# A change to a kernel

A Trainium2 kernel in raw Bass. Each change is traced through the code before it is run; then its result is given, and at the end why.

## The inputs

From the reference program:

~~~python
kernel_name = 'mk_xattn_ffn_d1_seqx_r4_fa3e8d'
~~~

The reference program's inputs, by name, type and shape:

~~~text
x: float32 [8, 256, 512]
fside_S2_0: float32 [256]
ctx_2048: float32 [8, 256, 512]
L0_xattn_k: float32 [32, 512]
L0_ffn_gate_w: float32 [8, 512]
L0_ffn_shared_wg: float32 [704, 512]
L0_ffn_shared_wu: float32 [704, 512]
L0_ffn_shared_wd: float32 [512, 704]
L0_ffn_exp_wg: float32 [8, 352, 512]
L0_ffn_exp_wu: float32 [8, 352, 512]
L0_ffn_exp_wd: float32 [8, 512, 352]
~~~

## The kernel

This version passes the check below. Parts that the changes do not touch are left out, as marked.

~~~python
from contextlib import ExitStack
import concourse.bass as bass
from concourse import mybir
ALU = mybir.AluOpType
ACT = mybir.ActivationFunctionType
AX_X = mybir.AxisListType.X
F32 = mybir.dt.float32
F16 = mybir.dt.float16
I32 = mybir.dt.int32
U32 = mybir.dt.uint32
P = 128
B, S, L = 8, 256, 512
NH = 8
H = S // NH
LB = L // P
HG = 8
G = H // HG
RG = HG * NH
TG = B * RG
Q = TG // P
T = B * S
COLS = B * NH * NH
E = 8
FF = 352
FK = -(-FF // P)
SFF = 704
SM = -(-SFF // P)
HALF = SFF % P
SH_GU = LB * 2 * SFF
SH_W = SH_GU + SM * L
SH_PIECE = 1024
SH_PIECES = -(-SH_W // SH_PIECE)
EX_W = 2 * LB * FF + FK * L
EX_PARTS = 4
EX_PIECE = EX_W // EX_PARTS
TILES = 2 * T // P + E - 1
EROWS = T + P
TROWS = E * EROWS + P
RING = 4
EPS = 1e-5
ROUTE_SCALE = 2.5
WS = 256.0
SLOTS = -(-TILES // RING) * RING
# ... lines 44 to 48 left out
def xattn_moe(nc, x, ctx, ctx_hidden, skip, krev, gate_w, shared_w, expert_w, consts, table0, zeros, out):
# ... lines 50 to 54 left out
    pair_rows = nc.dram_tensor("pair_rows", [TROWS, 2 * L], F16).ap()
    table = nc.dram_tensor("pair_table", [TROWS, 2], I32).ap()
    with ExitStack() as stack:
        def sb(name, shape, dt):
            return stack.enter_context(nc.sbuf_tensor(name, shape, dt))
        def sem(name):
            return stack.enter_context(nc.semaphore(name))
# ... lines 62 to 85 left out
        experts = arena[:, :].bitcast(F16)
        x_tok = [sb(f"x_tok{i}", [P, Q, L], F32) for i in range(2)] + [x_tok2]
        normed = sb("normed", [P, Q, L], F32)
        mixT = sb("mixT", [P, LB * TG], F32)
        xf = sb("xf", [P, 2, LB, TG], F16)
        xfh, xfl = xf[:, 0], xf[:, 1]
        silu = sb("silu", [P, 512], F32)
        hm = sb("hm", [P, 512], F32)
        skipped = [hm, silu]
        hTh = sb("hTh", [P, SM, TG], F16)
        hTl = sb("hTl", [P, SM, TG], F16)
# ... lines 97 to 112 stand in the diff
        minus_half = con[:, 4 * P + 8:4 * P + 12]
        first_row = con[:, 4 * P + 12:4 * P + 20]
# ... lines 115 to 135 left out
        rank = sb("rank", [P, Q, E], F32)
# ... lines 137 to 147 left out
        pad_row = sb("pad_row", [P, E], I32)
        past, past_n = (mixT[0:1, EX_PIECE + i * SLOTS * E:EX_PIECE + (i + 1) * SLOTS * E]
                        .rearrange("p (t e) -> p t e", e=E) for i in range(2))
        t_start = mixT[0:1, EX_PIECE + 2 * SLOTS * E:EX_PIECE + 2 * SLOTS * E + SLOTS]
# ... lines 152 to 154 left out
        tile_w = sb("tile_w", [1, SLOTS], I32)
        tile_need = sb("tile_need", [1, SLOTS], I32)
# ... lines 157 to 171 stand in the diff
        ctx_in = [sem(f"ctx_in{g}") for g in range(G)]
        cT_in = [sem(f"cT_in{g}") for g in range(G)]
# ... lines 174 to 177 left out
        filt_ready = sem("filt_ready")
# ... lines 179 to 185 stand in the diff
        pads_sent = sem("pads_sent")
# ... lines 187 to 198 left out
        skip_ready = sem("skip_ready")
# ... lines 200 to 209 left out
        xf_ready = sem("xf_ready")
        xf_high = sem("xf_high")
        xf_low = sem("xf_low")
# ... lines 213 to 218 left out
        pair_ready = sem("pair_ready")
# ... lines 220 to 223 left out
        hl_ready = sem("hl_ready")
        down_ready = sem("down_ready")
        base_ready = sem("base_ready")
# ... lines 227 to 232 stand in the diff
        dve_step = sem("dve_step")
# ... lines 234 to 246 left out
        def turns_of(name, g):
# ... lines 248 to 250 left out
            elif name == "skip":
                for q in range(Q):
                    yield skip_done, Q * g + q + 1
# ... lines 254 to 268 stand in the diff
            return bank[6 + (n + k) % 2]
# ... lines 270 to 296 left out
        def down_bank(g, q):
            return bank[4 + (q if isinstance(g, int) and g == G - 1 else q % 2)]
        def half_tile(m):
# ... lines 300 to 309 stand in the diff
            def load_filter(s):
                if s > 0:
                    sp.wait_ge(filt_ready, s)
                sp.dma_start(filt_raw.rearrange("p (t l) -> p t l", t=2), filters[s]).then_inc(filt_in, 16)
            def load_rows(dst, src, done):
                for b2 in range(2):
                    sp.dma_start(dst[b2 * RG:(b2 + 1) * RG, :, :],
                                 src.rearrange("(q t) r l -> t r q l", t=2)[b2]).then_inc(done, 16)
            def load_context(g):
                sp.wait_ge(skip_done, Q * g)
                load_rows(ctx_tok, ctx_rows[g], ctx_in[g])
            def load_hidden(g):
                sp.dma_start(cT[g % 2], ctx_hidden[g]).then_inc(cT_in[g], 16)
# ... lines 323 to 326 left out
            def load_shared(i):
                if i >= DOWN_AT:
                    sp.dma_start(shared_raw(i), shared_w[:, (i - DOWN_AT) * SH_PIECE:(i - DOWN_AT + 1) * SH_PIECE]
                                 ).then_inc(shared_in[i], 16)
                    return
                for half in range(shared_loads(i)):
                    at = shared_w.offset + d_n + half * (SFF - HALF) + i * P
                    sp.dma_start(as_piece(shared_raw(i), i)[:, :, half, :],
# ... lines 335 to 347 stand in the diff
                    sp.wait_ge(gu_ready, SM * g)
                for q in range(Q):
                    sp.wait_ge(xf_low, Q * g + q + 1)
                    sp.dma_start(xf[:, :, :, q * P:(q + 1) * P].rearrange("p t a c -> p (t a) c"),
                                 kept[g][:, q].rearrange("p t l -> p (t l)"), transpose=True).then_inc(xf_in, 16)
# ... lines 353 to 360 left out
            sp.wait_ge(filt_stored, 16)
# ... lines 362 to 390 stand in the diff
                load_filter(s0 + 2)
                if g < G - 1:
                    sp.wait_ge(mix_done, HG * g)
# ... lines 394 to 400 stand in the diff
                    store(out_rows[g - 2], x_tok[(g - 2) % 3], base_stored)
                if g < G - 1:
# ... lines 403 to 409 stand in the diff
                    load_rows(x_tok[0], x_rows[3], x_in[3])
                for h in range(5, HG + 2):
                    if s0 + h < H:
                        load_filter(s0 + h)
            sp.wait_ge(rows_sent, 16 * 2 * Q * 2)
            load_piece(0, 0)
            load_piece(0, 1)
# ... lines 417 to 434 stand in the diff
                sp.dma_start(xg[slot], pair_rows[bass.ds(row_of(t), P), :], transpose=True).then_inc(rows_in[slot], 16)
            def load_ids(t, slot):
                sp.dma_start(ids[slot][:], table[bass.ds(row_of(t), P), :]).then_inc(ids_in[slot], 16)
# ... lines 438 to 452 stand in the diff
                if t >= RING + 2:
# ... lines 454 to 475 left out
        def _(pool):
# ... lines 477 to 489 left out
            def first_outer():
                v, c = heads(vT[0])[:, :, 0:NH], heads(cT[0])[:, :, 0:NH]
                pool.wait_ge(cT_in[0], 16)
                for q in range(Q):
# ... lines 494 to 496 left out
                    for b in range(pairs_of):
                        a = slice(pairs_of * q + b, None, B)
                        shape = [P, LB, NH, NH]
                        last = nc.gpsimd.tensor_tensor(to[:, :, b], v[:, a, None, :].to_broadcast(shape),
                                                       c[:, a, :, None].to_broadcast(shape), ALU.mult)
                    last.then_inc(kv_ready, 1)
            def low_parts(s):
                if s not in DVE_LOWS:
                    pool.wait_ge(kvh_ready, s + Q)
                    for lb in range(LB):
                        c = slice(lb * COLS, (lb + 1) * COLS)
                        nc.gpsimd.tensor_tensor(kvl[s % SPLITS][:, c], kv[s % 2][:, c], kvh[s % SPLITS][:, c],
                                                ALU.subtract).then_inc(kvl_by_pool, 1)
# ... lines 510 to 521 stand in the diff
                pool.wait_ge(pair_ready, g + 1)
                pool.wait_ge(xf_low, Q * (g + 1))
                for q in range(Q):
# ... lines 525 to 535 stand in the diff
                        nc.gpsimd.indirect_dma_start(out=table, out_offset=place(q, k), in_=pair[:, q, k, :],
                                                     in_offset=None).then_inc(pairs_stored, 16)
            def piece(i):
# ... lines 539 to 552 stand in the diff
                        pool.wait_ge(cT_in[g + 1], 16)
                    if s0 + h + 2 < H:
                        outer(s0 + h + 2)
                    if g == 0 and h == 2:
                        inverse_root(1)
                    elif h == 0 and g >= 2:
# ... lines 559 to 567 stand in the diff
                    pool.wait_ge(init_done, 48)
                else:
# ... lines 570 to 578 stand in the diff
                if other is not None:
# ... lines 580 to 584 left out
                pool.wait_ge(base_stored, 32 * G)
# ... lines 586 to 602 left out
        def _(pe):
# ... lines 604 to 617 left out
            def convolve(s, blocks=range(LB)):
# ... lines 619 to 621 left out
                for n in blocks:
# ... lines 623 to 626 left out
                    last = split_products(
# ... lines 628 to 630 left out
            def transpose_tile(dst, src, done):
                for lb in range(LB):
                    last = nc.tensor.transpose(dst[:, lb * P:(lb + 1) * P], src(lb), ident)
# ... lines 634 to 639 left out
            def skip_sum(g, q):
                t = take()
                pe.wait_ge(skip_ready, Q * g + q + 1)
                nc.tensor.matmul(t, block8, skipped[q % 2][:], start=True, stop=True).then_inc(skipsum_ready, 1)
            def mix_out(g, tiles=range(Q)):
                pe.wait_ge(mix_done, HG * (g + 1))
# ... lines 646 to 651 stand in the diff
                for q in range(Q):
                    last = split_products(
# ... lines 654 to 656 left out
                last.then_inc(logit_ready, 1)
            def ranks(g):
# ... lines 659 to 661 left out
                for k in range(Q):
                    last = nc.tensor.matmul(t[:, (k + 1) * E:(Q + 1) * E].rearrange("p (q e) -> p q e", e=E), ones16,
# ... lines 664 to 749 left out
            logits(G - 1)
# ... lines 751 to 757 stand in the diff
            gate_up(G - 1, 1, pairs_of_banks[1], 1)
# ... lines 759 to 767 left out
            def tile_gate_up(t, slot, n, w):
                pe.wait_ge(rows_in[slot], 16 * n)
                for half in range(2):
                    last = split_products(
# ... lines 772 to 776 left out
            def tile_hidden(t):
                pe.wait_ge(r_hm, t + 1)
                for k in range(FK):
                    c = min(k * P, FF - P)
                    last = nc.tensor.transpose(bank[3][:, k * P:(k + 1) * P], hm[:, c:c + P], ident)
                last.then_inc(r_hT, 1)
            def tile_down(t, w):
# ... lines 784 to 786 left out
                last = split_products(
                    bank[4],
                    lambda k: (hgh[:, k * P:(k + 1) * P], hgl[:, k * P:(k + 1) * P]),
# ... lines 790 to 795 stand in the diff
            down(G - 1, 3, first=SM // 2)
            following = weights_of(1), need_of(1)
            tile_hidden(0)
            for t in range(1, RING + 1):
                w, need = following
                pe.wait_ge(piece_l, need)
# ... lines 802 to 804 left out
                tile_down(t - 1, weights_of(t - 1))
# ... lines 806 to 812 stand in the diff
                    tile_gate_up(t, u % RING, j + u // RING + 1, weights_of(t))
# ... lines 814 to 821 left out
        def _(act):
# ... lines 823 to 843 left out
            def layer_norm(src, done):
                for q in range(Q):
                    nc.scalar.activation(normed[:, q, :], src[:, q, :], ACT.Identity, bias=shift[:, q:q + 1],
# ... lines 847 to 856 stand in the diff
                    act.wait_ge(mix_done, HG * (g - 1))
                for q in tiles:
                    act.wait_ge(tokT_ready, Q * g + q + 1)
                    nc.scalar.copy(vT[g % 2].rearrange("p (a t) -> p a t", a=LB)[:, :, q * P:(q + 1) * P],
                                   turn_bank("prep", g, q).rearrange("p (a t) -> p a t", a=LB)
                                   ).then_inc(tokT_done, 1)
# ... lines 863 to 878 stand in the diff
                nc.scalar.activation(score[:], turn_bank("xf", g, 0)[:, 0:Q * E].rearrange("p (q e) -> p q e", e=E),
                                     ACT.Sigmoid, scale=1 / WS).then_inc(score_ready, 1)
            def gated(g, m, gate=GATE):
                act.wait_ge(gu_ready, SM * g + m + 1)
                p = slice(0, HALF if half_tile(m) else P)
                nc.scalar.activation(silu[p, :], gate[p, :], ACT.Silu, scale=1 / WS).then_inc(silu_ready, 1)
# ... lines 885 to 905 stand in the diff
                nc.scalar.activation(shared_piece(i, d_h, gu_h), as_piece(raw, i), ACT.Copy, scale=WS)
                nc.scalar.activation(raw, raw, ACT.Copy, scale=WS).then_inc(piece_h, 1)
# ... lines 908 to 921 stand in the diff
                    if g == G - 1 and h == HG:
# ... lines 923 to 940 left out
                    elif h == 3:
# ... lines 942 to 967 stand in the diff
            def tile_out(t, slot, n):
# ... lines 969 to 974 left out
            def tile_hidden_high(t):
                act.wait_ge(r_hT, t + 1)
                nc.scalar.copy(hgh, bank[3][:, 0:FK * P]).then_inc(r_hh, 1)
            tile_silu(0)
            tile_hidden_high(0)
# ... lines 980 to 987 stand in the diff
                    expert(E - 1, *(first_half, second_half)[t - 1])
# ... lines 989 to 1000 left out
        def _(dve):
            steps = [0]
            def link(*ins):
                for i in ins:
                    i.then_inc(dve_step, 1)
                    steps[0] += 1
                dve.wait_ge(dve_step, steps[0])
# ... lines 1008 to 1027 left out
            def finish(s, h, g):
                products(s, h, g)
                total(s, h)
            def products(s, h, g, blocks=range(LB)):
                if s > 0:
                    dve.wait_ge(mix_done, s)
                for n in blocks:
                    dve.wait_ge(conv_ready, LB * s + n + 1)
                    c = heads(cT[g % 2])[:, n * B:(n + 1) * B, h * NH:(h + 1) * NH]
                    nc.vector.tensor_tensor(
                        prod[:, n * COLS:(n + 1) * COLS].rearrange("p (b j i) -> p b j i", i=NH, j=NH),
                        bank[n].rearrange("p (b j i) -> p b j i", i=NH, j=NH),
                        c[:, :, None, :].to_broadcast([P, B, NH, NH]), ALU.mult).then_inc(prod_done, 1)
            def total(s, h):
                dve.wait_ge(prod_done, LB * s + LB)
                nc.vector.tensor_reduce(heads(mixT)[:, :, h * NH:(h + 1) * NH],
                                        prod.rearrange("p (a j i) -> p a j i", i=NH, j=NH), AX_X, ALU.add
                                        ).then_inc(mix_done, 1)
# ... lines 1046 to 1052 left out
            def value_moments(g):
                dve.wait_ge(x_in[g], 32)
                moments(x_tok[g % 3])
            def values(g):
                dve.wait_ge(rstd_ready, (0 if g == 0 else 2 * g - 1) + 1)
                shift_by(v_shift_ready)
            def skip_product(g, q):
                if q >= 2:
                    dve.wait_ge(skipsum_ready, Q * g + q - 1)
                if g > 1:
                    dve.wait_ge(hl_ready, SM * (g - 2) + 4 + q // 2)
                dve.wait_ge(v_ready, Q * g + q + 1)
                dve.wait_ge(ctx_in[g], 32)
                nc.vector.scalar_tensor_tensor(out=skipped[q % 2][:], in0=ctx_tok[:, q, :], scalar=skip_col[:, g:g + 1],
                                               in1=normed[:, q, :], op0=ALU.mult, op1=ALU.mult).then_inc(skip_ready, 1)
            def skip_term(g, q):
                dve.wait_ge(skipsum_ready, Q * g + q + 1)
# ... lines 1070 to 1075 stand in the diff
                link(*[nc.vector.max_index(topi[:, q, :], top[:, q, :], score[:, q, :]) for q in range(Q)])
                link(nc.vector.tensor_copy(topf[:], topi[:, :, 0:2]))
# ... lines 1078 to 1085 left out
            def pairs(g):
                t = turn_bank("rank", g, 0)
                if g > 0:
                    dve.wait_ge(pairs_stored, 16 * 2 * Q * g)
                    dve.wait_ge(rows_sent, 16 * 2 * Q * g)
                dve.wait_ge(rank_ready, g + 1)
                link(nc.vector.tensor_tensor(rank[:], t[:, 0:Q * E].rearrange("p (q e) -> p q e", e=E),
                                             next_row[:, None, :].to_broadcast([P, Q, E]), ALU.add))
                nc.vector.tensor_tensor(next_row[:], next_row[:], t[:, Q * E:(Q + 1) * E], ALU.add
                                        ).then_inc(rank_used, 1)
                for k in range(2):
                    i = nc.vector.tensor_tensor(rankhot[:, :, k, :], onehot[:, :, k, :], rank[:], ALU.mult)
                    link(i)
                link(nc.vector.tensor_reduce(rowf[:], rankhot[:], AX_X, ALU.add))
                link(nc.vector.tensor_copy(row[:], rowf[:]),
                     nc.vector.tensor_scalar(pad_row[:], next_row[:], part_no, None, ALU.add),
                     nc.vector.tensor_scalar(tok_ids[:], row_base, float(RG * g), None, ALU.add),
                     nc.vector.tensor_tensor(wsum[:], top[:, :, 0], top[:, :, 1], ALU.add))
                link(nc.vector.tensor_scalar(wsum[:], wsum[:], 1e-20, None, ALU.add))
                link(nc.vector.reciprocal(winv[:], wsum[:]))
                link(nc.vector.tensor_tensor(wtop[:], top[:, :, 0:2], winv[:, :, None].to_broadcast([P, Q, 2]), ALU.mult))
                link(nc.vector.tensor_scalar(pair[:, :, :, 1].bitcast(F32), wtop[:], ROUTE_SCALE / WS, None, ALU.mult),
                     nc.vector.tensor_copy(pair[:, :, 0, 0], tok_ids[:]))
                nc.vector.tensor_copy(pair[:, :, 1, 0], tok_ids[:]).then_inc(pair_ready, 1)
            def tile_table():
# ... lines 1111 to 1124 left out
                link(nc.vector.tensor_tensor(t_row[:], t_row[:], t_start, ALU.subtract),
                     nc.vector.tensor_scalar(tile_w[:], t_exp[:], float(E - 1), float(2 * EX_W), ALU.min, ALU.mult))
# ... lines 1127 to 1133 stand in the diff
                link(nc.vector.tensor_tensor(t_start[:, follows], t_start[:, follows], t_exp[:, follows], ALU.subtract))
                link(nc.vector.tensor_scalar(tile_prev[:], t_start, 16.0, None, ALU.mult))
                nc.vector.tensor_scalar(tile_row[:], t_row[:], float(E * EROWS // P), float(P), ALU.min, ALU.mult
                                        ).then_inc(tiles_ready, 1)
            def gated(g, m, up=UP):
                dve.wait_ge(silu_ready, SM * g + m + 1)
# ... lines 1140 to 1150 left out
            def add_shared(g, q):
                dve.wait_ge(down_ready, Q * g + q + 1)
                r = x_tok[g % 3][:, q, :]
                nc.vector.scalar_tensor_tensor(out=r, in0=down_bank(g, q), scalar=1 / WS, in1=r, op0=ALU.mult,
                                               op1=ALU.add).then_inc(base_ready, 1)
            def mixed(g):
                for q in range(Q):
# ... lines 1158 to 1161 left out
                    nc.vector.scalar_tensor_tensor(out=r, in0=turn_bank("out", g, q), scalar=1 / WS, in1=r,
                                                   op0=ALU.mult, op1=ALU.add).then_inc(x1_done, 1)
                dve.wait_ge(x1_done, Q * (g + 1))
                moments(x_tok[g % 3])
            def mixed_shift(g):
                dve.wait_ge(rstd_ready, (2 * g + 2 if g < G - 1 else 2 * G - 1) + 1)
# ... lines 1168 to 1174 stand in the diff
            def expert(e, *parts):
                for c in parts or range(EX_PARTS):
                    expert_piece(e, c)
# ... lines 1178 to 1220 left out
            for g in range(1, G):
                s0 = g * HG
                low_parts(s0 + 1)
                products(s0, 0, g)
                mixed(g - 1)
# ... lines 1226 to 1235 stand in the diff
                if g == 1:
# ... lines 1237 to 1239 left out
                for h in range(3, HG):
                    if h > 3:
                        low_parts(s0 + h + 1)
                    if h == 4:
                        pairs(g - 1)
                    if g == 1 and h == 3:
                        products(s0 + 3, 3, g, range(LB - 1, LB))
# ... lines 1247 to 1252 stand in the diff
                        skip_term(g + 1, 2 * h - 2 * HG + 4)
                        skip_term(g + 1, 2 * h - 2 * HG + 5)
                    gated(g - 1, h - 2)
                    if g < G - 1 and HG - 3 <= h < HG - 1:
# ... lines 1257 to 1288 stand in the diff
                nc.vector.scalar_tensor_tensor(out=hm[:, 0:FF], in0=bank[1][:, 0:FF], scalar=1 / WS,
                                               in1=silu[:, 0:FF], op0=ALU.mult, op1=ALU.mult).then_inc(r_hm, 1)
            def tile_hidden_low(t):
                dve.wait_ge(r_hh, t + 1)
                nc.vector.tensor_tensor(hgl, bank[3][:, 0:FK * P], hgh, ALU.subtract).then_inc(r_hl, 1)
# ... lines 1294 to 1347 left out
    last = np.concatenate([np.zeros((E, L, FK * P - FF), ed.dtype), ed[:, :, whole:]], -1)
# ... lines 1349 to 1367 left out
~~~

## The check

Each version is built for the chip and then run in the instruction-level simulator with its race detector on. The run must end, and the outputs must be finite and agree with the reference within bounds. A version can fail by a data race, a semaphore race, a deadlock, NaN or inf, wrong values, a read of memory that it has not written, or a refusal by the build. The simulator fills memory that was never written with NaN and refuses most reads of bytes that still belong to an earlier tile.

## Change 1, to the kernel above

~~~diff
--- before.py
+++ after.py
@@ -97,16 +97,19 @@
         stages = sb("stages", [P, 2 * EX_PIECE], F32)
         stage = [stages[:, 0:EX_PIECE], stages[:, EX_PIECE:2 * EX_PIECE],
                  x_tok[1].rearrange("p q l -> p (q l)")[:, 0:EX_PIECE], mixT[:, 0:EX_PIECE]]
-        early = [e * EX_W + EX_W for e in range(3)]
+        early = {1: 3 * EX_W, 2: 4 * EX_W, 4: 5 * EX_W}
+        order = [0, 2, 1] + list(range(3, E))
         def raw_piece(e, c):
-            if isinstance(e, int) and 1 <= e <= 2:
+            if e in early:
                 return arena[:, early[e] + c * EX_PIECE:early[e] + (c + 1) * EX_PIECE]
             return stage[c]
+        def high_done(e, c):
+            return SH_PIECES + order.index(e) * EX_PARTS + c + 1
+        def low_count(e):
+            return EX_PARTS * (e if e > 1 else 1)
         kept = [b.bitcast(F16).rearrange("p (q t l) -> p q t l", q=Q, t=2)
                 for b in (stages[:, 0:Q * L], stages[:, 0:Q * L], ctx_tok.rearrange("p q l -> p (q l)"),
                           normed.rearrange("p q l -> p (q l)"))]
-        def feed(g, q):
-            return normed[:, q, :] if g < G - 1 else skipped[q % 2][:]
         con = sb("con", [P, CONST_W], F32)
         ident, block8, before, ones = (con[:, i * P:(i + 1) * P] for i in range(4))
         iota8 = con[:, 4 * P:4 * P + 8]
@@ -157,15 +160,14 @@
         tile_prev = sb("tile_prev", [1, SLOTS], I32)
         turned_rows = xf.rearrange("p t a c -> p (t a c)").bitcast(F32)
         x2 = x_tok2.rearrange("p q l -> p (q l)")
-        hidden = [t.rearrange("p m c -> p (m c)").bitcast(F32)[:, 0:SH_PIECE] for t in (hTh, hTl)]
-        shared_stage = [turned_rows[:, 0:SH_PIECE], turned_rows[:, SH_PIECE:2 * SH_PIECE], stage[0][:, 0:SH_PIECE],
-                        turned_rows[:, 0:SH_PIECE], stage[1][:, 0:SH_PIECE], hidden[0], hidden[1],
-                        x2[:, 0:SH_PIECE], x2[:, SH_PIECE:2 * SH_PIECE]]
+        hidden = [t.rearrange("p m c -> p (m c)").bitcast(F32)[:, TG:TG + SH_PIECE] for t in (hTh, hTl)]
+        shared_stage = [turned_rows[:, 0:SH_PIECE], turned_rows[:, SH_PIECE:2 * SH_PIECE],
+                        x2[:, 0:SH_PIECE], x2[:, SH_PIECE:2 * SH_PIECE], stage[0][:, 0:SH_PIECE],
+                        stage[1][:, 0:SH_PIECE], x2[:, 0:SH_PIECE], hidden[0], hidden[1]]
         ids = [sb(f"ids{i}", [P, 2], I32) for i in range(RING)]
         xg = [normed[:, i, :].bitcast(F16).rearrange("p (a t) -> p a t", t=P) for i in range(RING)]
-        yg = [x_tok[0][:, i, :] for i in range(RING)]
-        hgh = xfh[:, 2, 0:FK * P]
-        hgl = xfl[:, 2, 0:FK * P]
+        yg = [turned_rows[:, i * L:(i + 1) * L] for i in range(RING)]
+        hgh, hgl = (mixT[:, EX_PIECE + i * FK * P // 2:EX_PIECE + (i + 1) * FK * P // 2].bitcast(F16) for i in range(2))
         const_in = sem("const_in")
         small_in = sem("small_in")
         x_in = [sem(f"x_in{g}") for g in range(G)]
@@ -179,7 +181,7 @@
         filt_split_h = sem("filt_split_h")
         shared_in = [sem(f"shared_in{i}") for i in range(SH_PIECES)]
         stage_in = [sem(f"stage_in{i}") for i in range(RING)]
-        early_in = [[sem(f"early_in{e}{c}") for c in range(EX_PARTS)] for e in range(1, 3)]
+        early_in = {e: [sem(f"early_in{e}{c}") for c in range(EX_PARTS)] for e in early}
         init_done = sem("init_done")
         base_stored = sem("base_stored")
         rows_sent = sem("rows_sent")
@@ -227,6 +229,7 @@
         piece_h = sem("piece_h")
         shared_l = sem("shared_l")
         piece_l = sem("piece_l")
+        piece_l_pool = sem("piece_l_pool")
         gate_split_h = sem("gate_split_h")
         gate_split_l = sem("gate_split_l")
         tiles_ready = sem("tiles_ready")
@@ -254,15 +257,18 @@
             elif name == "out":
                 for q in range(Q):
                     yield x1_done, Q * g + q + 1
+            elif name == "feed":
+                for q in range(Q):
+                    yield xf_low, Q * g + q + 1
             elif name == "xf":
                 yield score_ready, g + 1
             elif name == "rank":
                 yield rank_used, g + 1
         turn_order = [("prep", 0), ("skip", 0), ("prep", 1), ("skip", 1)]
         for g in range(1, G):
-            turn_order += [("out", g - 1), ("xf", g - 1), ("rank", g - 1)]
+            turn_order += [("out", g - 1), ("feed", g - 1), ("xf", g - 1), ("rank", g - 1)]
             turn_order += [("prep", g + 1), ("skip", g + 1)] if g < G - 1 else []
-        turn_order += [("out", G - 1), ("xf", G - 1), ("rank", G - 1)]
+        turn_order += [("out", G - 1), ("feed", G - 1), ("xf", G - 1), ("rank", G - 1)]
         turn_read = [t for name, g in turn_order for t in turns_of(name, g)]
         def turn_bank(name, g, k):
             n = sum(len(list(turns_of(*w))) for w in turn_order[:turn_order.index((name, g))])
@@ -300,10 +306,11 @@
             return isinstance(m, int) and m == 0
         half = EX_PARTS // 2
         first_half, second_half = tuple(range(half)), tuple(range(half, EX_PARTS))
-        split_after = (4, 2, 2, 0, 2, 2)
-        pieces_after = [[divmod(i, EX_PARTS) for i in range(2 * EX_PARTS + sum(split_after[:m]),
-                                                            2 * EX_PARTS + sum(split_after[:m + 1]))]
+        split_after = (0, 2, 3, 1, 2, 2)
+        pieces_after = [[divmod(i, EX_PARTS) for i in range(3 * EX_PARTS + sum(split_after[:m]),
+                                                            3 * EX_PARTS + sum(split_after[:m + 1]))]
                         for m in range(SM)]
+        pieces_last = [divmod(i, EX_PARTS) for i in range(3 * EX_PARTS + sum(split_after), (E - 1) * EX_PARTS)]
         block = stack.enter_context(nc.Block())
         @block.sync
         def _(sp):
@@ -335,13 +342,13 @@
                                  bass.AP(shared_w.tensor, at, [shared_w.ap[0], [2 * SFF, LB], [1, P]])
                                  ).then_inc(shared_in[i], 16)
             def load_piece(e, c):
-                done = early_in[e - 1][c] if isinstance(e, int) and 1 <= e <= 2 else stage_in[c]
+                done = early_in[e][c] if e in early else stage_in[c]
                 sp.dma_start(raw_piece(e, c), expert_w[bass.ds(e, 1), :, c * EX_PIECE:(c + 1) * EX_PIECE]
                              .rearrange("e p n -> (e p) n")).then_inc(done, 16)
             def load_expert(e, *parts):
-                before = 0 if isinstance(e, int) and e == 3 else e - 1
                 for c in parts or range(EX_PARTS):
-                    sp.wait_ge(piece_l, before * EX_PARTS + c + 1)
+                    if e not in early:
+                        sp.wait_ge(piece_l, low_count(0 if e == 3 else 3 if e == 5 else e - 1) - EX_PARTS + c + 1)
                     load_piece(e, c)
             def turn_rows(g):
                 if g > 0:
@@ -362,29 +369,29 @@
             load_filter(0)
             load_rows(ctx_tok, ctx_rows[0], ctx_in[0])
             load_filter(1)
-            load_shared(0)
             load_rows(x_tok[1], x_rows[1], x_in[1])
             sp.dma_start(table, table0).then_inc(init_done, 16)
             sp.dma_start(pair_rows[E * EROWS:TROWS, :], zeros.bitcast(F16)).then_inc(init_done, 16)
             sp.dma_start(out[T:T + P, :], zeros).then_inc(init_done, 16)
-            load_filter(2)
+            load_hidden(1)
+            load_shared(0)
             load_shared(1)
             load_shared(2)
-            load_hidden(1)
+            load_filter(2)
+            load_shared(3)
             load_filter(3)
             load_shared(4)
-            load_context(1)
             load_filter(4)
             load_shared(5)
-            sp.wait_ge(shared_l, 1)
-            load_shared(3)
             load_filter(5)
-            load_shared(6)
+            load_context(1)
             load_filter(6)
             load_shared(7)
             load_filter(7)
             load_shared(8)
             load_filter(HG)
+            sp.wait_ge(shared_l, 3)
+            load_shared(6)
             load_filter(HG + 1)
             for g in range(1, G):
                 s0 = g * HG
@@ -394,7 +401,7 @@
                     load_hidden(g + 1)
                 load_filter(s0 + 3)
                 if g == 1:
-                    sp.wait_ge(shared_l, 4)
+                    sp.wait_ge(shared_l, 2)
                 turn_rows(g - 1)
                 if g >= 2:
                     sp.wait_ge(base_ready, Q * (g - 1))
@@ -403,7 +410,7 @@
                     load_context(g + 1)
                 load_filter(s0 + 4)
                 if g == 1:
-                    sp.wait_ge(shared_l, SH_PIECES)
+                    sp.wait_ge(shared_l, 7)
                     load_rows(x_tok[2], x_rows[2], x_in[2])
                 elif g == 2:
                     sp.wait_ge(base_stored, 32)
@@ -417,18 +424,23 @@
             sp.wait_ge(base_stored, 32 * 2)
             load_piece(0, 2)
             sp.wait_ge(mix_done, H)
-            for c in range(EX_PARTS):
-                load_piece(1, c)
+            load_expert(2)
+            load_expert(1)
             sp.wait_ge(outT_ready, Q * G)
             load_piece(0, 3)
-            for c in range(EX_PARTS):
-                load_piece(2, c)
             turn_rows(G - 1)
-            load_expert(3)
             sp.wait_ge(base_ready, Q * (G - 1))
             store(out_rows[G - 2], x_tok[(G - 2) % 3], base_stored)
-            load_expert(E - 4)
-            load_expert(E - 3)
+            load_expert(3)
+            sp.wait_ge(base_stored, 32 * (G - 1))
+            sp.wait_ge(rows_sent, 16 * 2 * Q * (G - 1))
+            load_expert(4)
+            sp.wait_ge(pair_ready, G)
+            for e in range(E):
+                r = sp.value_load(pad_row[0:1, e:e + 1], min_val=0, max_val=TROWS - P)
+                sp.dma_start(pair_rows[bass.ds(r, P), :], kept[G - 1][:, 0].rearrange("p t l -> p (t l)")
+                             ).then_inc(pads_sent, 16)
+            load_expert(5)
             def row_of(t):
                 return sp.value_load(tile_row[0:1, bass.ds(t, 1)], min_val=0, max_val=TROWS - P)
             def load_tile(t, slot):
@@ -438,15 +450,17 @@
             sp.wait_ge(tiles_ready, 1)
             sp.wait_ge(pads_sent, 16 * E)
             sp.wait_ge(rows_sent, 16 * 2 * Q * G)
+            load_tile(0, 0)
+            load_tile(1, 1)
+            load_expert(6)
+            load_tile(2, 2)
+            load_tile(3, 3)
             sp.wait_ge(pairs_stored, 16 * 2 * Q * G)
             for t in range(RING):
-                load_tile(t, t)
                 load_ids(t, t)
-                if t < 2:
-                    load_expert(E - 2, *(first_half, second_half)[t])
-            load_expert(E - 1)
             sp.wait_ge(base_ready, Q * G)
             store(out_rows[G - 1], x_tok[(G - 1) % 3], base_stored)
+            load_expert(E - 1)
             for t in range(RING, 2 * RING):
                 sp.wait_ge(r_gu, t - RING + 1)
                 load_tile(t, t % RING)
@@ -510,12 +524,6 @@
             def inverse_root(n):
                 pool.wait_ge(var_ready, n + 1)
                 nc.gpsimd.tensor_tensor(rstd[:], var_eps[:], minus_half, ALU.pow).then_inc(rstd_ready, 1)
-            def feed_low(g):
-                for q in range(Q):
-                    pool.wait_ge(xf_ready, Q * g + q + 1)
-                    pool.wait_ge(xf_high, Q * g + q + 1)
-                    nc.gpsimd.tensor_tensor(kept[g][:, q, 1, :], feed(g, q), kept[g][:, q, 0, :], ALU.subtract
-                                            ).then_inc(xf_low, 1)
             def place(q, k):
                 return bass.IndirectOffsetOnAxis(ap=row[:, q, k:k + 1], axis=0)
             def send_rows(g):
@@ -525,11 +533,6 @@
                     for k in range(2):
                         nc.gpsimd.indirect_dma_start(out=pair_rows, out_offset=place(q, k), in_=kept[g][:, q].rearrange("p t l -> p (t l)"),
                                                      in_offset=None).then_inc(rows_sent, 16)
-            def send_pads():
-                for e in range(E):
-                    behind = bass.IndirectOffsetOnAxis(ap=pad_row[:, e:e + 1], axis=0)
-                    nc.gpsimd.indirect_dma_start(out=pair_rows, out_offset=behind, in_=kept[G - 1][:, 0].rearrange("p t l -> p (t l)"),
-                                                 in_offset=None).then_inc(pads_sent, 16)
             def send_pairs():
                 for q in range(Q):
                     for k in range(2):
@@ -539,14 +542,25 @@
                 pool.wait_ge(piece_h, i + 1)
                 nc.gpsimd.tensor_tensor(shared_piece(i, d_l, gu_l), as_piece(shared_raw(i), i),
                                         shared_piece(i, d_h, gu_h), ALU.subtract).then_inc(shared_l, 1)
+            def expert_low(e, c):
+                pool.wait_ge(piece_h, high_done(e, c))
+                at, raw = e * (2 * EX_W) + c * EX_PIECE, raw_piece(e, c)
+                for i in range(2):
+                    w = slice(i * EX_PIECE // 2, (i + 1) * EX_PIECE // 2)
+                    last = nc.gpsimd.tensor_tensor(experts[:, at + EX_W:at + EX_W + EX_PIECE][:, w], raw[:, w],
+                                                   experts[:, at:at + EX_PIECE][:, w], ALU.subtract)
+                last.then_inc(piece_l_pool, 1)
             pool.wait_ge(const_in, 16)
             inverse_root(0)
             first_outer()
             outer(1)
-            pieces_at = {(0, 3): [0], (0, 4): [1], (0, 5): [2], (0, 6): [3], (1, 0): [4], (1, 1): [5], (1, 2): [6, 7], (1, 3): [8]}
+            pieces_at = {(0, 3): [0], (0, 4): [1], (0, 5): [2], (0, 6): [3], (0, 7): [4], (1, 0): [5], (1, 1): [6],
+                         (1, 3): [7], (1, 4): [8]}
             for g in range(G):
                 s0 = g * HG
                 for h in range(HG):
+                    if 0 < g < G - 1 and h == 4:
+                        inverse_root(2 * g + 1)
                     low_parts(s0 + h)
                     if h == HG - 2 and g < G - 1:
                         pool.wait_ge(tokT_done, Q * (g + 2))
@@ -559,9 +573,6 @@
                         send_pairs()
                     elif g > 0 and h == 1:
                         inverse_root(2 * g)
-                        feed_low(g - 1)
-                    elif g > 0 and h == HG - 3 and g < G - 1:
-                        inverse_root(2 * g + 1)
                     for i in pieces_at.get((g, h), ()):
                         piece(i)
                 if g == 0:
@@ -570,9 +581,9 @@
                     send_rows(g - 1)
             send_pairs()
             inverse_root(2 * G - 1)
-            feed_low(G - 1)
+            for c in range(EX_PARTS):
+                expert_low(1, c)
             send_rows(G - 1)
-            send_pads()
             send_pairs()
             def add_tile(t, slot, own, other):
                 pool.wait_ge(r_y, t + 1)
@@ -646,6 +657,7 @@
                 for q in tiles:
                     transpose_tile(take(), lambda lb: mixT[:, lb * TG + q * P:lb * TG + (q + 1) * P], outT_ready)
             def logits(g):
+                turn[0] += Q
                 t = take()
                 pe.wait_ge(xf_in, 16 * Q * (g + 1))
                 pe.wait_ge(gate_split_l, 1)
@@ -751,7 +763,7 @@
             def weights_of(t):
                 return pe.value_load(tile_w[0:1, bass.ds(t, 1)], min_val=0, max_val=(E - 1) * 2 * EX_W)
             def need_of(t):
-                return pe.value_load(tile_need[0:1, t:t + 1], min_val=EX_PARTS, max_val=E * EX_PARTS)
+                return pe.value_load(tile_need[0:1, t:t + 1], min_val=EX_PARTS, max_val=(E - 1) * EX_PARTS)
             pe.wait_ge(prod_done, LB * H)
             pairs_of_banks = ((GATE, UP), (bank[0], bank[1]))
             gate_up(G - 1, 0)
@@ -790,6 +802,7 @@
                     lambda k: (experts[:, bass.ds(w + 2 * LB * FF + k * L, L)],
                                experts[:, bass.ds(w + EX_W + 2 * LB * FF + k * L, L)]), FK)
                 last.then_inc(r_down, 1)
+            pe.wait_ge(piece_l_pool, EX_PARTS)
             pe.wait_ge(piece_l, first_need)
             down(G - 1, 3, end=SM // 2)
             tile_gate_up(0, 0, 1, first_weights)
@@ -806,7 +819,7 @@
                 if t < RING:
                     following = weights_of(t + 1), need_of(t + 1)
                 tile_hidden(t)
-            pe.wait_ge(piece_l, E * EX_PARTS)
+            pe.wait_ge(piece_l, (E - 1) * EX_PARTS)
             with pe.Fori(1, (TILES - 3) // RING) as j:
                 for u in range(1, RING + 1):
                     t = RING * j + u
@@ -847,10 +860,8 @@
                                          scale=rstd[:, q:q + 1]).then_inc(done, 1)
             def values(g):
                 act.wait_ge(v_shift_ready, g + 1)
-                if g == 1:
-                    act.wait_ge(skip_ready, Q)
-                if g >= 2:
-                    act.wait_ge(xf_low, Q * (g - 1))
+                if g >= 1:
+                    act.wait_ge(skip_ready, Q * g)
                 layer_norm(x_tok[g % 3], v_ready)
             def turned(g, tiles=range(Q)):
                 if g >= 2:
@@ -863,16 +874,14 @@
             def feed_norm(g):
                 act.wait_ge(shift_ready, g + 1)
                 if g == 0:
-                    act.wait_ge(shared_l, 5)
+                    act.wait_ge(shared_l, 6)
                 elif g == 1:
                     act.wait_ge(rows_sent, 16 * 2 * Q)
-                elif g == G - 1:
-                    act.wait_ge(hl_ready, SM * g)
                 for q in range(Q):
-                    if g == G - 1 and q >= 2:
+                    if q >= 2:
                         act.wait_ge(xf_low, Q * g + q - 1)
                     x, by = x_tok[g % 3][:, q, :], dict(bias=shift[:, q:q + 1], scale=rstd[:, q:q + 1])
-                    nc.scalar.activation(feed(g, q), x, ACT.Identity, **by).then_inc(xf_ready, 1)
+                    nc.scalar.activation(turn_bank("feed", g, q), x, ACT.Identity, **by).then_inc(xf_ready, 1)
                     nc.scalar.activation(kept[g][:, q, 0, :], x, ACT.Identity, **by).then_inc(xf_high, 1)
             def scores(g):
                 act.wait_ge(logit_ready, g + 1)
@@ -885,21 +894,29 @@
                 act.wait_ge(hm_done, SM * g + m + 2)
                 if g > 0:
                     act.wait_ge(down_ready, Q * g)
-                else:
-                    act.wait_ge(shared_l, 7)
+                elif m == 2:
+                    act.wait_ge(shared_l, SH_PIECES)
                 nc.scalar.copy(hTh[p, bass.ds(m, 1), :].rearrange("p o t -> p (o t)"), hm[p, :]).then_inc(hh_ready, 1)
             def expert(e, *parts):
                 for c in parts or range(EX_PARTS):
                     high = experts[:, e * (2 * EX_W) + c * EX_PIECE:e * (2 * EX_W) + (c + 1) * EX_PIECE]
-                    if 2 <= e <= 3 and c == 0:
-                        act.wait_ge(piece_l, EX_PARTS * e)
-                    if e == 4 and c == 0:
-                        act.wait_ge(rows_sent, 16 * 2 * Q * (G - 1))
-                    if 1 <= e <= 2:
-                        act.wait_ge(early_in[e - 1][c], 16)
+                    if e == 3 and c == 0:
+                        act.wait_ge(piece_l_pool, EX_PARTS)
+                    elif e == 4 and c == 0:
+                        act.wait_ge(piece_l, low_count(2))
+                    elif e == 5 and c == 0:
+                        act.wait_ge(piece_l, low_count(4))
+                    if e in early:
+                        act.wait_ge(early_in[e][c], 16)
                     else:
-                        act.wait_ge(stage_in[c], 16 * max(e - 1, 1))
+                        act.wait_ge(stage_in[c], 16 * (1 + [0, 3, 5, 6, 7].index(e)))
                     nc.scalar.activation(high, raw_piece(e, c), ACT.Copy, scale=WS).then_inc(piece_h, 1)
+            def expert_for_pool(e, c):
+                act.wait_ge(early_in[e][c], 16)
+                raw = raw_piece(e, c)
+                at = e * (2 * EX_W) + c * EX_PIECE
+                nc.scalar.activation(experts[:, at:at + EX_PIECE], raw, ACT.Copy, scale=WS)
+                nc.scalar.activation(raw, raw, ACT.Copy, scale=WS).then_inc(piece_h, 1)
             def shared(i):
                 act.wait_ge(shared_in[i], 16 * shared_loads(i))
                 raw = shared_raw(i)
@@ -908,14 +925,15 @@
             act.wait_ge(filt_all_in, 16)
             nc.scalar.activation(filt_split[:, 0:KREV], filt_all, ACT.Copy, scale=WS).then_inc(filt_split_h, 1)
             nc.scalar.activation(filt_all, filt_all, ACT.Copy, scale=WS).then_inc(filt_split_h, 1)
+            values(0)
             turn_filter(0)
-            values(0)
             first_high_parts()
             high_parts(1)
             next_parts(1)
             act.wait_ge(small_in, 32)
             nc.scalar.activation(gate_h[:], gate_raw[:], ACT.Copy, scale=WS).then_inc(gate_split_h, 1)
-            shared_at = {(0, 3): [0], (0, 4): [1], (0, 5): [2], (0, 6): [3], (0, 7): [4], (0, 8): [5], (1, 1): [6], (1, 2): [7, 8]}
+            shared_at = {(0, 3): [0], (0, 4): [1], (0, 5): [2], (0, 6): [3], (0, 7): [4], (0, 8): [5], (1, 1): [6],
+                         (1, 2): [7, 8]}
             for g in range(G):
                 s0 = g * HG
                 for h in range(1, HG + 1):
@@ -942,26 +960,28 @@
                         scores(g - 1)
                         gated(g - 1, 0)
                     elif h > 3:
+                        if g < G - 1 and h == 4:
+                            values(g + 1)
                         gated(g - 1, h - 3)
-                    if 0 < g < G - 1 and h == 4:
-                        values(g + 1)
             act.wait_ge(mix_done, H)
             expert(0, 0)
             gated(G - 2, SM - 1)
             expert(0, 1, 2)
             feed_norm(G - 1)
             expert(0, 3)
-            expert(1, 0, 1)
+            expert(2)
+            expert_for_pool(1, 0)
+            expert_for_pool(1, 1)
             scores(G - 1)
-            expert(1, 2, 3)
+            expert_for_pool(1, 2)
+            expert_for_pool(1, 3)
             gates = (GATE, bank[0])
             for m in range(SM):
                 gated(G - 1, m, gates[m % 2])
                 for e, c in pieces_after[m]:
                     expert(e, c)
-            act.wait_ge(base_stored, 32 * (G - 1))
-            expert(E - 3)
-            expert(E - 2)
+            for e, c in pieces_last:
+                expert(e, c)
             def tile_silu(t):
                 act.wait_ge(r_gate, t + 1)
                 nc.scalar.activation(silu[:, 0:FF], bank[0][:, 0:FF], ACT.Silu, scale=1 / WS).then_inc(r_silu, 1)
@@ -980,8 +1000,6 @@
             act.wait_ge(down_ready, Q * G)
             for t in range(1, RING + 1):
                 tile_silu(t)
-                if t == 1:
-                    act.wait_ge(base_stored, 32 * G)
                 tile_out(t - 1, (t - 1) % RING, (t - 1) // RING + 1)
                 tile_hidden_high(t)
                 if t <= 2:
@@ -1070,6 +1088,12 @@
                 t, r = turn_bank("skip", g, q), x_tok[g % 3][:, q, :]
                 link(nc.vector.tensor_tensor(t, t, ctx_tok[:, q, :], ALU.mult))
                 nc.vector.tensor_tensor(r, t, r, ALU.add).then_inc(skip_done, 1)
+            def feed_low(g, tiles=range(Q)):
+                for q in tiles:
+                    dve.wait_ge(xf_ready, Q * g + q + 1)
+                    dve.wait_ge(xf_high, Q * g + q + 1)
+                    nc.vector.tensor_tensor(kept[g][:, q, 1, :], turn_bank("feed", g, q), kept[g][:, q, 0, :],
+                                            ALU.subtract).then_inc(xf_low, 1)
             def pick(g):
                 dve.wait_ge(score_ready, g + 1)
                 link(*[nc.vector.max(top[:, q, :], score[:, q, :]) for q in range(Q)])
@@ -1127,7 +1151,7 @@
                 link(nc.vector.tensor_scalar(t_start, t_exp[:], float(E - 1), None, ALU.min),
                      nc.vector.tensor_scalar(tile_prev[:], tile_no, 1.0, None, ALU.add))
                 follows = slice(1, SLOTS)
-                link(nc.vector.tensor_scalar(tile_need[:], t_start, float(EX_PARTS), float(EX_PARTS), ALU.mult, ALU.add),
+                link(nc.vector.tensor_scalar(tile_need[:], t_start, 1.0, float(EX_PARTS), ALU.max, ALU.mult),
                      nc.vector.tensor_tensor(t_exp[:, follows], t_exp[:, follows], t_start[:, 0:SLOTS - 1], ALU.is_equal),
                      nc.vector.tensor_scalar(tile_prev[:], tile_prev[:], 1, None, ALU.arith_shift_right))
                 link(nc.vector.tensor_copy(t_start, tile_prev[:]))
@@ -1168,7 +1192,7 @@
                 shift_by(shift_ready)
             def expert_piece(e, c):
                 at = e * (2 * EX_W) + c * EX_PIECE
-                dve.wait_ge(piece_h, SH_PIECES + e * EX_PARTS + c + 1)
+                dve.wait_ge(piece_h, high_done(e, c))
                 nc.vector.scalar_tensor_tensor(
                     out=experts[:, bass.ds(at + EX_W, EX_PIECE)], in0=raw_piece(e, c), scalar=WS,
                     in1=experts[:, bass.ds(at, EX_PIECE)], op0=ALU.mult, op1=ALU.subtract).then_inc(piece_l, 1)
@@ -1226,10 +1250,20 @@
                 total(s0, 0)
                 mixed_shift(g - 1)
                 if g > 1:
-                    for q in range(Q):
-                        add_shared(g - 2, q)
+                    add_shared(g - 2, 0)
+                    feed_low(g - 1, range(0, 2))
+                    add_shared(g - 2, 1)
+                    feed_low(g - 1, range(2, Q))
+                    add_shared(g - 2, 2)
+                    add_shared(g - 2, 3)
                 low_parts(s0 + 2)
-                finish(s0 + 1, 1, g)
+                if g == 1:
+                    feed_low(0, range(0, 2))
+                    products(s0 + 1, 1, g)
+                    feed_low(0, range(2, Q))
+                    total(s0 + 1, 1)
+                else:
+                    finish(s0 + 1, 1, g)
                 low_parts(s0 + 3)
                 finish(s0 + 2, 2, g)
                 low_parts(s0 + 4)
@@ -1247,6 +1281,8 @@
                         total(s0 + 3, 3)
                     else:
                         finish(s0 + h, h, g)
+                    if h == 3 and g < G - 1:
+                        value_moments(g + 1)
                     if g == G - 1 and h == HG - 1:
                         expert(0, 0)
                     if g < G - 1 and h >= HG - 2:
@@ -1257,32 +1293,36 @@
                         skip_product(g + 1, 2 * h - 2 * HG + 6)
                         skip_product(g + 1, 2 * h - 2 * HG + 7)
                     if h == 3 and g < G - 1:
-                        value_moments(g + 1)
                         values(g + 1)
             mixed(G - 1)
             add_shared(G - 2, 0)
             mixed_shift(G - 1)
             add_shared(G - 2, 1)
+            feed_low(G - 1, range(0, 1))
+            expert(0, 2)
+            feed_low(G - 1, range(1, 3))
             add_shared(G - 2, 2)
-            expert(0, 2)
+            feed_low(G - 1, range(3, Q))
+            expert(0, 3)
             add_shared(G - 2, 3)
-            expert(0, 3)
-            expert(1, 0)
+            expert(2, 0, 1)
             pick(G - 1)
-            expert(1, 1, 2, 3)
+            expert(2, 2, 3)
             ups = (UP, bank[1])
             for m in range(SM):
                 gated(G - 1, m, ups[m % 2])
+                if m == 0:
+                    pairs(G - 1)
                 for e, c in pieces_after[m]:
                     expert(e, c)
-                    if m == c == 0:
-                        pairs(G - 1)
                 if m == 3:
                     tile_table()
-            expert(E - 3)
+            for e, c in pieces_last[0:2]:
+                expert(e, c)
             add_shared(G - 1, 0)
             add_shared(G - 1, 1)
-            expert(E - 2)
+            for e, c in pieces_last[2:]:
+                expert(e, c)
             def tile_gated(t):
                 dve.wait_ge(r_gu, t + 1)
                 dve.wait_ge(r_silu, t + 1)
~~~

### Trace

1. Hunks in order.
 - Raw expert weights: `early` holds experts 1, 2, 4 at arena words 3, 4, 5 × `EX_W`. Conversion order is 0, 2, 1, 3, …; `high_done` and `low_count` are new; `feed` goes.
 - `hidden`, `shared_stage`, `yg`, `hgh`, `hgl` move. `early_in` becomes a dict and `piece_l_pool` is new.
 - PSUM turns gain four "feed" turns per group. `split_after` and `pieces_last` change.
 - SP: shared and expert loads reorder, pads move from Pool, tile loads move.
 - Pool: `feed_low` goes, `expert_low(1, c)` arrives, `inverse_root` moves.
 - PE: `turn[0] += Q`, new needs, a `piece_l_pool` wait.
 - ACT: feeds into PSUM; waits on `rows_sent`, `base_stored` and `hl_ready` go or move.
 - DVE: `feed_low`, `value_moments` earlier, `tile_need` by max, expert pieces reorder.

2. Sizes: H=32, HG=8, G=4, Q=4, SM=6, SH_PIECES=9, EX_W=2816+1536=4352, EX_PIECE=1088. Expert e's fp16 pair fills arena words [4352e, 4352(e+1)). Raw 1 therefore sits in expert 3's place [13056,17408), raw 2 in expert 4's [17408,21760), raw 4 in expert 5's [21760,26112).

3. Do the counts agree? DVE lows go 0, 2, 3, 4, …, so `low_count` gives 4, 8, 12, 16, …. `expert(4)` waits 8 (raw 2 consumed), `expert(5)` waits 16 (raw 4 consumed), `expert(3)` waits `piece_l_pool` 4 (raw 1 consumed). `high_done(2,0)`=9+4+1=14 matches ACT's 0, 2, 1 order. Stage reuse: load 3 waits c+1, load 5 waits 8+c+1, load 6 waits 16+c+1, load 7 waits 20+c+1. All match the preceding user of `stage[c]`.

4. `tile_need` = max(e,1)·4: expert 0 or 1 needs 4, 2 needs 8, 7 needs 28. Expert 1 is covered by `pe.wait_ge(piece_l_pool, EX_PARTS)`. Pieces 12 to 21 come from `split_after` (sum 10), 22 to 27 from `pieces_last`; then expert 7. The total is 28 = (E-1)·4.

5. Feed banks: can feed 0 overwrite an unread bank? It follows two turns after out 2; `shift_ready` comes after `x1_done` Q(g+1). Feed 2 waits `xf_low` Qg+1, the read of feed 0. PE skips four turns, and `take()` follows `xf_low` through the new `turns_of`. DVE's subtract has one PSUM input, which is legal under the Trainium skill's PSUM page. ACT writes and DVE reads alternate between banks.

6. Cycles around feeds: `feed_norm(0)` waits `shared_l` 6, which is piece 5 at Pool (1,0). Piece 6 waits on SP for `shared_l` 3, then x rows 2 wait 7 from Pool (1,1). `values(g+1)` on DVE waits on `inverse_root(2g+1)`, which Pool reaches at the start of h=4 after `value_moments` at h=3. No cycle shows.

7. `hidden` starts at word 512, the fp16 column 1024, which is m=2. ACT waits `shared_l` 9 at m=2 and DVE follows `hh_ready`. Closed.

8. `hgh`, `hgl` take mixT words 1088 to 1471, over `past` and part of `past_n` on partition 0. DVE links `tile_table` before `tile_gated`, whose `r_hm` leads through PE to `hgh`. Closed. `yg` covers `xf`, whose last PE readers precede `down_ready` Q·G, on which ACT waits.

9. SP's pads read `pad_row` after `pair_ready` 4 and source normed; `load_tile` waits `pads_sent` 16·8 and `rows_sent` 128 before overwriting normed. Closed.

10. Which waits left with the old expert code? The earlier ACT code had

 `if e == 4 and c == 0: act.wait_ge(rows_sent, 16 * 2 * Q * (G - 1))`

 and separately, before expert 5, `act.wait_ge(base_stored, 32 * (G - 1))`. The count 96 means the rows of g=0, 1, 2 have left. `kept[2]` is `ctx_tok`; `kept[0]` and `kept[1]` lie in `stages`. The base store of g=2 reads `x_tok[2]`. So the earlier code withheld writes into expert 4's place until the scatter had read `ctx_tok`, and withheld expert 5's place until the store had read `x_tok2`. The wait's position one expert earlier indicates `ctx_tok` reaches into [17408,21760). The arena layout itself is left out.

11. What now writes expert 4's place first? SP does

 `sp.wait_ge(mix_done, H)` / `load_expert(2)`.

 Expert 2 is in `early`, so `load_expert` waits nothing more and `load_piece` fills words 17408 onward. The earlier SP waits are `rows_sent` 16·2·Q·2=64, which covers g=0 and 1 only, and `base_stored` 64. The wait for 96 now stands later, before `load_expert(4)`.

12. Does `mix_done` 32 imply the g=2 scatter is done? Pool issues `send_rows(2)` after its h=7 body at g=3: `send_rows(g - 1)` under `else:`. Each of its 8 indirect DMAs reads `kept[2]` and signals only `rows_sent`. DVE's `total(31, 7)` raises `mix_done` to 32 after `prod_done`, with no wait on `rows_sent`. `pairs(2)` waits 64, and `pairs(3)`, which waits 96, is later. No printed edge orders the scatter reads before SP's write.

13. Could queues order them? The scatter goes out from Pool and the load from SP. The Trainium skill on DMA states that nothing orders DMAs across engines other than a completion semaphore. The old loads of raw 1 and 2 went to words 8704 to 17407, below expert 4's place, so `mix_done` sufficed there. The new address is the one the removed wait guarded.

14. Could the old wait have been merely early for a `ctx_tok` wholly in expert 5's place? That remains possible, since the new SP wait before the 5·EX_W load fits that layout, or one straddling the boundary. A wholly expert-5 layout would make the old separate placement pointless, so an overlap with expert 4 is likelier.

15. Weighing: counts, banks and cycles close. The riskiest access is raw expert 2's DMA into 4·EX_W against the g=2 row scatter from `ctx_tok`. The forecast is an unordered write against those reads, a data race, with the omitted layout the main uncertainty.

Verdict before the run: it fails with a data race (chance of passing: 43 in 100).

### Result

The version deadlocked.

~~~text
DeadlockException: Deadlock detected!
simulate(): machine quiescent with 13 timeline(s) still parked — deadlock:
  Core 0: ACT waits for DVE, DVE waits for ACT.
  The program has branches, so an instruction said to be still to come may never run.
  Core 0: ACT is stuck at I-6653 (EventSemaphore, just before kernel.py:859): v_shift_ready (Sem175) is 2 and must be >= 3. DVE I-7462 (TensorScalarPtr, kernel.py:1069) would add 1, but comes 3 instructions after I-7457, where DVE is stuck; 1 more instruction would add to it.
  Core 0: DVE is stuck at I-7457 (EventSemaphore, just before kernel.py:1169): silu_ready (Sem190) is 1 and must be >= 2. ACT I-6659 (Activation, kernel.py:893) would add 1, but comes 5 instructions after I-6653, where ACT is stuck; 22 more instructions would add to it.
  Core 0: PL is stuck at I-1056 (EventSemaphore, just before kernel.py:500): tokT_done (Sem170) is 8 and must be >= 12. ACT I-6664 (TensorCopy, kernel.py:871) would add 1, but comes 8 instructions after I-6653, where ACT is stuck; 7 more instructions would add to it.
  Core 0: PE is stuck at I-2298 (Matmult, kernel.py:644): v_ready (Sem167) is 8 and must be >= 9. ACT I-6654 (Activation, kernel.py:859) would ad
~~~

## Trying a fix

The message gives a cycle. ACT waits `v_shift_ready` 3, the wait of `values(2)`. DVE waits `silu_ready` 2, the wait of `gated(0, 1)`, which is SM*0+1+1. At g=1, DVE at h=3 runs `value_moments(2)`, `gated(0, 1)`, then `values(2)`. The change made ACT at h=4 run `values(2)` before `gated(0, 1)`, so each engine waits for what the other issues next. Pool's `tokT_done` 12, Q*(1+2), and PE's `v_ready` 9 follow from ACT; the PE line is cut. The two engines need one order. Moving DVE's `values` up would also do, but puts DVE's wait on Pool's `rstd_ready` before `gated`; swapping ACT's calls restores the order that passed. The same two lines mend g=2, with `v_shift_ready` 4 against `silu_ready` 8.

~~~diff
--- before.py
+++ after.py
@@ -961,7 +961,7 @@
                         gated(g - 1, 0)
                     elif h > 3:
+                        gated(g - 1, h - 3)
                         if g < G - 1 and h == 4:
                             values(g + 1)
-                        gated(g - 1, h - 3)
             act.wait_ge(mix_done, H)
             expert(0, 0)
~~~

ACT now issues `gated(g - 1, 1)` first, so DVE passes its wait and raises `v_shift_ready` for ACT. The early `value_moments` and `inverse_root` stay, and no count or space changes. The new risk is a fault that the stop at g=1 hid: raw expert 2 loads behind `mix_done` only, and the left-out arena layout decides whether that meets `ctx_tok`. The moved tail loads also remain untried. Chance of passing: 77 in 100.

The patched version passed the check.

The run confirms the swap; the patched version was not run on a chip. The patch cures the cycle and adds no wait. It gives up one part of the change, ACT's `values(g + 1)` ahead of its second `gated`; DVE's early `value_moments` and Pool's early `inverse_root` stay. The same lines serve g=2, and the check reported nothing else. The forecast's worry about raw expert 2 rested on the left-out arena layout, and the race detector reported nothing there. That load was not behind `mix_done` only: SP had also waited for `rows_sent` 256 and `base_stored` 64 before it.

## Why change 1 failed

The rule comes from the code: an engine's wait holds back every call that the engine lists after it. Two calls that each hand work between two engines therefore need an order on one engine that the other can meet.

Before the change, ACT and DVE both ran `gated` for the second block and then `values(g + 1)`, and that shared order protected them. On a chip the changed order would likely hang too, since the Trainium skill's page on debugging hangs names unsatisfiable semaphore waits as a kernel-level cause; it was not run there.

The trace in hindsight. Step 6 went wrong. It noted that `values(g+1)` on DVE needs `inverse_root(2g+1)`, checked that Pool reaches it after `value_moments`, and closed with "No cycle shows". It never placed DVE's `values` against DVE's `gated`, nor the moved ACT `values` against ACT's `gated`, though the printed listing and hunks show both. Step 15 repeats the fault when it says that the cycles close.

Steps 10 to 15 built a race on a guessed place for `ctx_tok`, and the run reported a deadlock instead. The patched version keeps `load_expert(2)` after `mix_done` unchanged and the race detector accepted it, so the overlap inferred in steps 10, 13 and 14 lacks support; on a chip that is not run.

The counts in steps 2 to 4 hold. Steps 9 to 12 drop the factor Q=4 from the `rows_sent` counts: 16·2·Q·G is 512, not 128, 16·2·Q·(G-1) is 384, not 96, and 16·2·Q·2 is 256, not 64.

To carry over. When a change moves a call that waits on another engine past a call that feeds that engine, write both engines' orders of the two calls side by side for one iteration, with the semaphore values, and check that they agree.
